# A change to a kernel

A Trainium2 kernel in Tile for eight cores. Each change is traced through the code before it is run; then its result is given, and at the end why.

## The inputs

From the reference program:

~~~python
kernel_name = 'mk_flamingo_gated_d1_seqx_r4_2bcc33'
~~~

The reference program's inputs, by name, type and shape, before any split over the cores:

~~~text
x: bfloat16 [8, 256, 512]
ctx_2048: bfloat16 [8, 256, 512]
mask_Bx1x2048_fk1: bfloat16 [8, 1, 512]
g_xattn: bfloat16 [1]
g_ffn: bfloat16 [1]
L0_xattn_Wq: bfloat16 [256, 256]
L0_xattn_bq: bfloat16 [256]
L0_xattn_Wk: bfloat16 [256, 256]
L0_xattn_bk: bfloat16 [256]
L0_xattn_Wv: bfloat16 [256, 256]
L0_xattn_bv: bfloat16 [256]
L0_ffn_Wr: bfloat16 [32, 512]
L0_ffn_U: bfloat16 [32, 512, 16]
L0_ffn_V: bfloat16 [32, 16, 512]
L0_ffn_attr: bfloat16 [32, 32]
L0_ffn_Wa: bfloat16 [1, 32]
~~~

## The kernel

This version passes the check below.

~~~python
from concourse import bass, mybir
from concourse.libnrt import PhysicalAddress
from concourse.masks import make_identity
from concourse.replica_groups import get_dma_mask_from_physical
import concourse.tile as tile
F32 = mybir.dt.float32
BF16 = mybir.dt.bfloat16
ALU = mybir.AluOpType
ACTF = mybir.ActivationFunctionType
ET = mybir.EngineType
AX = mybir.AxisListType
R8 = ("core_a", "core_b", "hbm")
T = 512
EPS = 1e-5
LIM_K, LIM_Q = 450.0, 200.0
def input_shard_spec():
    return {
        "x": (R8, None, None),
        "ctx_2048": (R8, None, None),
        "mask_Bx1x2048_fk1": (R8, None, None),
    }
def logical_to_phys(logical, node):
    for k in range(128):
        pa = PhysicalAddress.from_phys(k, node_id=node)
        if pa.to_logical() == logical:
            return pa
    raise AssertionError(logical)
def kernel(tc: tile.TileContext, ins: dict, outs: list) -> None:
    nc = tc.nc
    x_d, c_d, m_d = ins["x"], ins["ctx_2048"], ins["mask_Bx1x2048_fk1"]
    out = outs[0]
    V, G, S, P = nc.vector, nc.gpsimd, nc.scalar, nc.tensor
    FG = [(0, 128), (128, 64), (192, 64)]
    with (
        tc.sbuf_pool(name="const", bufs=1) as cp,
        tc.sbuf_pool(name="work", bufs=2) as wp,
        tc.sbuf_pool(name="epool", bufs=16) as ep,
        tc.psum_pool(name="ps_s", bufs=3) as ps_s,
        tc.psum_pool(name="ps_acc", bufs=1) as ps_acc,
        tc.psum_pool(name="ps_w", bufs=1) as ps_w,
    ):
        x_sb = cp.tile([128, 2, T], BF16, name="x_sb")
        ctx_sb = cp.tile([128, 2, T], BF16, name="ctx_sb")
        w_sb = cp.tile([128, 3, 2, 256], BF16, name="w_sb")
        bpad = cp.tile([1, 2, 16, 32], BF16, name="bpad")
        ident = cp.tile([128, 128], BF16, name="ident")
        ones = cp.tile([128, 128], BF16, name="ones")
        wT = cp.tile([128, 2, 2, 16, 32], BF16, name="wT")
        eps_t = cp.tile([128, 1], F32, name="eps_t")
        ones_t = cp.tile([128, 128], BF16, name="ones_t")
        bones = cp.tile([128, 4], BF16, name="bones")
        lim = cp.tile([128, 2], F32, name="lim")
        mhalf = cp.tile([128, 1], F32, name="mhalf")
        mone = cp.tile([128, 4], F32, name="mone")
        bvb = cp.tile([128, 256], BF16, name="bvb")
        msk = cp.tile([128, 4], BF16, name="msk")
        gg = cp.tile([128, 2], BF16, name="gg")
        wr_sb = cp.tile([32, T], BF16, name="wr_sb")
        attr_sb = cp.tile([32, 32], BF16, name="attr_sb")
        wa_sb = cp.tile([32, 1], BF16, name="wa_sb")
        with tc.manual_schedule(engines={ET.DVE, ET.Activation, ET.Pool, ET.SP}):
            nc.sync.dma_start(out=x_sb[:, 0], in_=x_d[0, 0:128, :])
            S.dma_start(out=x_sb[:, 1], in_=x_d[0, 128:256, :])
            V.memset(ones[:], 1.0)
            V.memset(bpad[:], 0.0)
            G.affine_select(ident[:], ones[:], [[-1, 128]], ALU.is_equal, 0.0, base=0, channel_multiplier=1)
            nc.sync.dma_start(out=w_sb[:, 0], in_=ins["L0_xattn_Wk"].rearrange("(a p) c -> p a c", p=128))
            S.dma_start(out=w_sb[:, 1], in_=ins["L0_xattn_Wq"].rearrange("(a p) c -> p a c", p=128))
            nc.sync.dma_start(out=ctx_sb[:], in_=c_d[0].rearrange("(a p) t -> p a t", p=128))
            V.memset(eps_t[:], EPS)
            V.memset(wT[:], 0.0)
            S.dma_start(out=bpad[:, 0, :, 0:16], in_=ins["L0_xattn_bk"].rearrange("(o h d) -> o h d", o=1, d=16))
            S.preload_act_table_set("natural_log_exp_and_others")
            nc.sync.dma_start(out=bpad[:, 1, :, 0:16], in_=ins["L0_xattn_bq"].rearrange("(o h d) -> o h d", o=1, d=16))
            nc.sync.dma_start(out=w_sb[:, 2], in_=ins["L0_xattn_Wv"].rearrange("(a p) c -> p a c", p=128))
            V.memset(bpad[:, 0, :, 16:17], 1.0)
            V.memset(bpad[:, 1, :, 17:18], 999424.0)
            V.memset(ones_t[:], 1.0 / T)
            V.memset(lim[:, 0:1], LIM_K)
            V.memset(lim[:, 1:2], LIM_Q)
            V.memset(mhalf[:], -0.5)
            G.memset(mone[:], -1.0)
            G.dma_start(out=msk[:], in_=m_d[0, 0].rearrange("(p c) -> p c", c=4))
            G.dma_start(out=gg[:, 0:1], in_=ins["g_xattn"].rearrange("(o c) -> o c", o=1).broadcast_to([128, 1]))
            G.dma_start(out=gg[:, 1:2], in_=ins["g_ffn"].rearrange("(o c) -> o c", o=1).broadcast_to([128, 1]))
            G.dma_start(out=bvb[:], in_=ins["L0_xattn_bv"].rearrange("(o c) -> o c", o=1).broadcast_to([128, 256]))
            nc.sync.dma_start(out=wr_sb[:], in_=ins["L0_ffn_Wr"][:, :])
            nc.sync.dma_start(out=attr_sb[:], in_=ins["L0_ffn_attr"][:, :])
            nc.sync.dma_start(out=wa_sb[:], in_=ins["L0_ffn_Wa"].rearrange("o a -> a o"))
        u_sb = cp.tile([128, 32, 64], BF16, name="u_sb")
        v_sb = cp.tile([128, 4, T], BF16, name="v_sb")
        st = cp.tile([128, 2, V.BN_STATS_DIM], F32, name="st")
        mv = cp.tile([128, 2, 2], F32, name="mv")
        rstd = cp.tile([128, 2], F32, name="rstd")
        wvT = cp.tile([128, 2, 256], BF16, name="wvT")
        bias = cp.tile([128, 8], F32, name="bias")
        kT = cp.tile([128, 4, T], BF16, name="kT")
        qT = cp.tile([128, 4, T], BF16, name="qT")
        vaug = cp.tile([128, 4, 16, 17], BF16, name="vaug")
        def w_half(wi, o, pool, tag, act=False):
            pt = pool.tile([128, 2, 128], BF16, name="pt", tag=tag)
            for a in range(2):
                P.transpose(pt[:, a], w_sb[:, wi, o, a * 128 : (a + 1) * 128], ident[:])
            dst = wT[:, wi, :, 8 * o : 8 * o + 8, 0:16]
            src = pt[:].rearrange("p a (h d) -> p a h d", d=16)
            if wi == 0:
                V.tensor_copy(dst, src)
                return
            for a in range(2):
                if act:
                    S.activation(dst[:, a], src[:, a], ACTF.Copy, scale=rstd[:, a : a + 1])
                else:
                    V.tensor_scalar(dst[:, a], src[:, a], rstd[:, a : a + 1], None, ALU.mult)
        def project(i, which, pool, tag, act=False):
            src = ctx_sb if which == 0 else xc
            dst = kT if which == 0 else qT
            pp = pool.tile([128, T], F32, name="pp", tag=tag)
            for a in range(2):
                P.matmul(
                    pp[:],
                    wT[:, which, a].rearrange("p h d -> p (h d)")[:, i * 128 : (i + 1) * 128],
                    src[:, a],
                    start=a == 0,
                    stop=a == 1,
                )
            kq[i, which] = pp
            if act is not None:
                evac_kq(i, which, act)
        kq = {}
        sqk = {}
        okc, okn = {}, {}
        accs = {}
        unopened = set()
        def acc_of(i):
            if i not in accs:
                accs[i] = ps_acc.tile([128, T], F32, name="acc", tag="acc")
                unopened.add(i)
            return accs[i]
        def opens(i):
            if i in unopened:
                unopened.remove(i)
                return True
            return False
        def square(i, which, eng):
            t = cp.tile([128, T], BF16, name=f"sqk{which}{i}")
            src = (kT if which == 0 else qT)[:, i]
            eng.tensor_tensor(t[:], src, src, ALU.mult)
            sqk[i, which] = t
        def check_norms(i0):
            k = i0 // 2
            ch = acc_of(k)[:, 272:336].rearrange("p (w i c j) -> p w i c j", w=2, i=2, c=4)
            for w in range(2):
                for i in range(2):
                    for c in range(4):
                        P.matmul(
                            ch[:, w, i, c],
                            sqk[i0 + i, w][:, c * 128 : (c + 1) * 128],
                            bones[:],
                            start=opens(k),
                            stop=True,
                            skip_group_check=True,
                        )
            mx = cp.tile([128, 2], F32, name=f"mx{i0}")
            V.tensor_reduce(mx[:], ch.rearrange("p w i c j -> p w (i c j)"), AX.X, ALU.max)
            okc[i0] = cp.tile([128, 2], BF16, name=f"okc{i0}")
            V.tensor_tensor(okc[i0][:], mx[:], lim[:], ALU.is_le)
        def count_ok(i0):
            cn = accs[i0 // 2][0:1, 336:337]
            for w in range(2):
                P.matmul(
                    cn, okc[i0][:, w : w + 1], ones[:, 0:1], start=False, stop=w == 1, skip_group_check=True
                )
            okn[i0] = cp.tile([1, 1], mybir.dt.int32, name=f"okn{i0}")
            V.tensor_copy(okn[i0][:], cn)
        def evac_kq(i, which, act):
            pp = kq.pop((i, which))
            dst = kT if which == 0 else qT
            o = dst[:, i].rearrange("k (c p) -> k c p", c=4)
            r = pp[:].rearrange("k (p c) -> k c p", c=4)
            b = bias[:, 4 * which + i : 4 * which + i + 1]
            if act == "split":
                S.activation(o[:, 0:2], r[:, 0:2], ACTF.Identity, bias=b)
                V.tensor_scalar(o[:, 2:4], r[:, 2:4], b, None, ALU.add)
            elif act:
                S.activation(o, r, ACTF.Identity, bias=b)
            else:
                V.tensor_scalar(o, r, b, None, ALU.add)
        def v_weights(pool, tag):
            pt = pool.tile([128, 2, 256], BF16, name="ptv", tag=tag)
            for a in range(2):
                for o in range(2):
                    P.transpose(pt[:, a, o * 128 : (o + 1) * 128], w_sb[:, 2, o, a * 128 : (a + 1) * 128], ident[:])
            V.tensor_copy(wvT[:], pt[:])
        bvm = cp.tile([128, 4, 256], BF16, name="bvm")
        def v_half(h, pool, tag):
            pp = pool.tile([128, 2, 256], F32, name="ppv", tag=tag)
            for c in (2 * h, 2 * h + 1):
                for a in range(2):
                    P.matmul(
                        pp[:, c % 2],
                        ctx_sb[:, a].rearrange("k (p c) -> k c p", c=4)[:, c],
                        wvT[:, a],
                        start=a == 0,
                        stop=a == 1,
                    )
            for c in (2 * h, 2 * h + 1):
                V.scalar_tensor_tensor(
                    vaug[:, c, :, 0:16],
                    pp[:, c % 2].rearrange("p (h d) -> p h d", d=16),
                    msk[:, c : c + 1],
                    bvm[:, c].rearrange("p (h d) -> p h d", d=16),
                    ALU.mult,
                    ALU.add,
                )
        tg = cp.tile([128, 2], F32, name="tg")
        itmg = cp.tile([128, 4], F32, name="itmg")
        tmz = cp.tile([128, 4], F32, name="tmz")
        def gate_exp():
            S.activation(tg[:], gg[:], ACTF.Exp, scale=2.0)
        def gates():
            G.tensor_scalar(tg[:], tg[:], 1.0, None, ALU.add)
            G.tensor_tensor(tg[:], tg[:], mone[:, 0:2], ALU.pow)
            G.tensor_scalar(tg[:], tg[:], -2.0, 1.0, ALU.mult, ALU.add)
            G.tensor_scalar(itmg[:], msk[:], tg[:, 0:1], None, ALU.mult)
            G.tensor_scalar(tmz[:], itmg[:], 0.0, 1e-30, ALU.is_equal, ALU.mult)
            G.tensor_tensor(itmg[:], itmg[:], tmz[:], ALU.add)
            G.tensor_tensor(itmg[:], itmg[:], mone[:], ALU.pow)
        xc = cp.tile([128, 2, T], BF16, name="xc")
        xcT = cp.tile([128, 4, 256], BF16, name="xcT")
        wrr = cp.tile([128, 4, 32], BF16, name="wrr")
        wrT = cp.tile([128, 4, 34], BF16, name="wrT")
        G.memset(wrT[:, :, 32], 1.0 / T)
        G.memset(wrT[:, :, 33], -1.0 / T)
        aw = cp.tile([128, 32], F32, name="aw")
        def prep_x():
            pt = ps_w.tile([128, 2, 4, 128], BF16, name="ptx", tag="w")
            for a in range(2):
                for c in range(4):
                    P.transpose(pt[:, a, c], xc[:, a].rearrange("k (p c) -> k c p", c=4)[:, c], ident[:])
            for a in range(2):
                V.tensor_copy(xcT[:, :, a * 128 : (a + 1) * 128], pt[:, a])
        def prep_router():
            pt = acc_of(0)[:, 340:500].rearrange("p (c s) -> p c s", c=5)
            for c in range(4):
                P.matmul(
                    pt[:, c],
                    wr_sb[:].rearrange("k (p c) -> k c p", c=4)[:, c],
                    ident[0:32, 0:32],
                    start=opens(0),
                    stop=True,
                    skip_group_check=True,
                )
            P.matmul(pt[0:32, 4], attr_sb[:], ident[0:32, 0:32], start=False, stop=True, skip_group_check=True)
            V.tensor_copy(wrr[:], pt[:, 0:4])
            atT = cp.tile([32, 32], BF16, name="atT")
            V.tensor_copy(atT[:], pt[0:32, 4])
            war = cp.tile([32, 128], BF16, name="war")
            V.tensor_copy(war[:], wa_sb[:].broadcast_to([32, 128]))
            router_in.extend([war, atT])
        router_in = []
        def prep_attr():
            war, atT = router_in
            pz = accs[1][:, 340:404].rearrange("p (w s) -> p w s", w=2)
            P.matmul(pz[:, 0], war[:], atT[:], start=False, stop=True, skip_group_check=True)
            for c in range(4):
                P.matmul(pz[:, 1], ones_t[:], wrr[:, c], start=False, stop=c == 3, skip_group_check=True)
            awl = cp.tile([128, 32], F32, name="awl")
            V.tensor_copy(awl[:], pz[:, 0])
            V.tensor_tensor(
                wrT[:, :, 0:32], wrr[:], pz[:, 1].unsqueeze(1).broadcast_to([128, 4, 32]), ALU.subtract
            )
            S.activation(aw[:], awl[:], ACTF.Exp, scale=-1.0)
        def router_gate():
            V.tensor_scalar(aw[:], aw[:], 1.0, None, ALU.add)
            V.reciprocal(aw[:], aw[:])
        uc = cp.tile([128, 4, T], BF16, name="uc")
        um = cp.tile([128, T], BF16, name="um")
        def u_view(c):
            return u_sb[:, :, c * 16 : (c + 1) * 16].rearrange("p s r -> p r s")
        um_ps = []
        def prep_um(half):
            if half == 0:
                um_ps.append(ps_w.tile([128, T], F32, name="pm", tag="w"))
            pm = um_ps[0]
            for c in (2 * half, 2 * half + 1):
                P.matmul(pm[:].rearrange("p (r s) -> p r s", r=16), ones_t[:], u_view(c), start=c == 0, stop=c == 3)
            if half == 1:
                V.tensor_copy(um[:], pm[:])
        def prep_u(c):
            G.tensor_tensor(
                uc[:, c].rearrange("p (r s) -> p r s", r=16),
                u_view(c),
                um[:].rearrange("p (r s) -> p r s", r=16),
                ALU.subtract,
            )
        at_t = [cp.tile([128, 4, n], BF16, name=f"at{g}") for g, (lo, n) in enumerate(FG)]
        x2_t = [cp.tile([128, 4, n], BF16, name=f"x2_{g}") for g, (lo, n) in enumerate(FG)]
        sq_t = [cp.tile([128, 4, n], BF16, name=f"sq{g}") for g, (lo, n) in enumerate(FG)]
        GRP = [(0, 0), (0, 64), (1, 0), (2, 0)]
        lands = [cp.tile([128, 8, T * n // 128], BF16, name=f"land{g}") for g, (lo, n) in enumerate(FG)]
        with tc.collective(
            replica_groups=[list(range(8))], shared_outs=[l[:] for l in lands], sems=3
        ) as cc:
            es = {}
            tail = {}
            def burst(n, hold=False, pre=0, pairs=(0, 1)):
                i, c = divmod(n, 4)
                held = None
                for pair in pairs:
                    sp = ps_s.tile([128, 2, T], F32, name="sp", tag="sp")
                    if pair == pairs[0]:
                        for _ in range(pre):
                            P.matmul(sp[:, 0], ident[:], x_sb[:, 0], start=True, stop=True)
                    for jj in range(2):
                        j = pair * 2 + jj
                        P.matmul(
                            sp[:, jj],
                            kT[32 * j : 32 * j + 32, i, c * 128 : (c + 1) * 128],
                            qT[32 * j : 32 * j + 32, i, :],
                            start=True,
                            stop=True,
                        )
                    e = ep.tile([128, 2, T], BF16, name="e")
                    es[n, pair] = e
                    def act(e=e, sp=sp):
                        S.activation(e[:], sp[:], ACTF.Exp, scale=0.25)
                    if hold and pair == 1:
                        held = act
                    else:
                        act()
                return held
            def pv(n, pair):
                i, c = divmod(n, 4)
                e = es.pop((n, pair))
                av = acc_of(i)[:, 0:272].rearrange("p (c h e) -> p c h e", c=4, h=4)
                for jj in range(2):
                    j = pair * 2 + jj
                    for tcn in range(4):
                        P.matmul(
                            av[:, tcn, j],
                            e[:, jj, tcn * 128 : (tcn + 1) * 128],
                            vaug[:, c, 4 * i + j],
                            start=opens(i),
                            stop=pair == 1 and c == 3 and jj == 1 and tcn == 3,
                            skip_group_check=True,
                        )
            def normalise(i, last):
                g, off = GRP[i]
                av = accs[i][:, 0:272].rearrange("p (c h e) -> p c h e", c=4, h=4)
                at = at_t[g][:, :, off : off + 64]
                r = wp.tile([128, 4, 4], F32, name="r")
                V.scalar_tensor_tensor(
                    r[:], av[:, :, :, 16], 1e-36, itmg[:].unsqueeze(2).broadcast_to([128, 4, 4]), ALU.max, ALU.mult
                )
                V.reciprocal(r[:], r[:])
                V.tensor_tensor(
                    at.rearrange("p c (h d) -> p c h d", d=16),
                    av[:, :, :, 0:16],
                    r[:].unsqueeze(3).broadcast_to([128, 4, 4, 16]),
                    ALU.mult,
                )
                if i >= 2:
                    add_x(i)
            def add_x(i):
                g, off = GRP[i]
                at, x2, sq = (t[:, :, off : off + 64] for t in (at_t[g], x2_t[g], sq_t[g]))
                E = V if i >= 1 else G
                E.tensor_tensor(x2, at, xcT[:, :, 64 * i : 64 * i + 64], ALU.add)
                E = G if i == 0 else V
                E.tensor_tensor(sq, x2, x2, ALU.mult)
            def exact_max(i0):
                mrow = cp.tile([1, 2, T], BF16, name=f"mrow{i0}")
                for i in range(2):
                    nc.sync.dma_start(
                        out=mrow[:, i].rearrange("o (c p) -> o c p", c=4),
                        in_=m_d[0].rearrange("o (p c) -> o c p", c=4),
                    )
                V.tensor_scalar(mrow[:], mrow[:], 1.0, None, ALU.subtract)
                for j in range(4):
                    nc.sync.dma_start(out=kT[32 * j + 17 : 32 * j + 18, i0 : i0 + 2], in_=mrow[:])
                nm = cp.tile([128, 4, 8], BF16, name=f"nm{i0}")
                mxr = cp.tile([128, 1], F32, name=f"mxr{i0}")
                for h in range(8):
                    i, j = i0 + h // 4, h % 4
                    for c in range(4):
                        sp = ps_w.tile([128, T], F32, name="spm", tag="w")
                        P.matmul(
                            sp[:],
                            qT[32 * j : 32 * j + 32, i, c * 128 : (c + 1) * 128],
                            kT[32 * j : 32 * j + 32, i, :],
                            start=True,
                            stop=True,
                        )
                        V.tensor_reduce(mxr[:], sp[:], AX.X, ALU.max)
                        V.tensor_scalar(nm[:, c, h : h + 1], mxr[:], -1.0, None, ALU.mult)
                nt = ps_w.tile([8, 4, 128], BF16, name="nt", tag="w")
                for c in range(4):
                    P.transpose(nt[:, c], nm[:, c], ident[:])
                nms = cp.tile([8, T], BF16, name=f"nms{i0}")
                V.tensor_copy(nms[:], nt[:].rearrange("h c p -> h (c p)"))
                for h in range(8):
                    i, j = i0 + h // 4, h % 4
                    nc.sync.dma_start(out=qT[32 * j + 16 : 32 * j + 17, i], in_=nms[h : h + 1, :])
                for n in range(4 * i0, max(es)[0] + 1):
                    i, c = divmod(n, 4)
                    for pair in range(2):
                        if (n, pair) not in es:
                            continue
                        e = es[n, pair]
                        for jj in range(2):
                            j = pair * 2 + jj
                            sp = ps_w.tile([128, T], F32, name="spr", tag="w")
                            P.matmul(
                                sp[:],
                                kT[32 * j : 32 * j + 32, i, c * 128 : (c + 1) * 128],
                                qT[32 * j : 32 * j + 32, i, :],
                                start=True,
                                stop=True,
                            )
                            sps = wp.tile([128, T], F32, name="sps")
                            V.tensor_copy(sps[:], sp[:])
                            S.activation(e[:, jj], sps[:], ACTF.Exp, scale=0.25)
            def guard(i0):
                assert all((n, pair) in es for n in range(4 * i0, max(es)[0]) for pair in range(2))
                engines = [ET.PE, ET.DVE, ET.Activation, ET.SP]
                ok = nc.values_load(okn[i0][:], engines=engines, min_val=0, max_val=256)
                with tc.If(ok < 256, preferred_fallthrough_block=False):
                    exact_max(i0)
            def ffn(g):
                lo, n = FG[g]
                last = g == 2
                hv = 128 // n
                w = T // hv
                at, x2, sq = at_t[g], x2_t[g], sq_t[g]
                def bank(shape, nm):
                    if last or g == 0 and nm == "y":
                        return ps_s.tile(shape, F32, name=nm, tag="sp")
                    return ps_w.tile(shape, F32, name=nm, tag="w")
                def score(dst, t, rhs, fresh):
                    for c in range(4):
                        for a in range(hv):
                            P.matmul(
                                dst[a * n : a * n + n], t[:, c], rhs(c), start=c == 0 and not fresh, stop=c == 3,
                                skip_group_check=True,
                            )
                def attn_back(dst, start):
                    pw = 128 // hv
                    for a in range(hv):
                        for c in range(4):
                            P.matmul(
                                dst[a * n : a * n + n].rearrange("k (p c) -> k c p", c=4)[:, c],
                                at[:, c],
                                ident[:, a * pw : a * pw + pw],
                                start=start and c == 0,
                                stop=not start and c == 3,
                                skip_group_check=True,
                            )
                def x_back(dst):
                    for a in range(hv):
                        P.matmul(
                            dst[a * n : a * n + n],
                            ident[:, lo % 128 : lo % 128 + n],
                            x_sb[:, lo // 128, a * w : a * w + w],
                            start=True,
                            stop=False,
                            skip_group_check=True,
                        )
                if last:
                    st3 = bank([128, 2, T], "stl")
                    stt, sst = st3[:, 0], st3[:, 1]
                    hub = bank([128, T], "hub")[:]
                else:
                    stt = sst = accs[1 + g][:, 408:443]
                sc, ss = stt[:, 0:34], sst[:, 34:35]
                if last:
                    hu = hub[:, 192:448].rearrange("k (m t) -> k m t", m=4)
                score(sc, x2, lambda c: wrT[:, c], not last)
                score(ss, sq, lambda c: ones_t[:, 0:1], not last)
                if not last:
                    scs = wp.tile([128, 35], F32, name=f"scs{g}")
                    V.tensor_copy(scs[:], stt[:, 0:35])
                    sc, ss = scs[:, 0:34], scs[:, 34:35]
                def hidden(hu, ms=range(4)):
                    for m in ms:
                        for c in range(4):
                            P.matmul(
                                hu[:, m],
                                uc[:, c, m * 128 : (m + 1) * 128],
                                x2[:, c],
                                start=c == 0,
                                stop=c == 3,
                            )
                if last:
                    hidden(hu)
                rs = wp.tile([128, 1], F32, name=f"rs{g}")
                vb = wp.tile([128, 1], F32, name=f"vb{g}")
                m8 = wp.tile([128, 8], F32, name=f"m8{g}")
                if last:
                    mm = wp.tile([128, 2], F32, name=f"mm{g}")
                    V.tensor_copy(mm[:], sc[:, 32:34])
                    V.max(m8[:], sc[:, 0:32])
                    V.tensor_scalar(vb[:], mm[:, 0:1], mm[:, 1:2], EPS, ALU.mult, ALU.add)
                    S.activation(rs[:], ss, ACTF.Ln, bias=vb[:])
                    S.activation(rs[:], rs[:], ACTF.Exp, scale=-0.5)
                else:
                    V.tensor_scalar(vb[:], sc[:, 32:33], sc[:, 33:34], EPS, ALU.mult, ALU.add)
                    V.max(m8[:], sc[:, 0:32])
                    V.tensor_tensor(vb[:], vb[:], ss, ALU.add)
                    G.tensor_tensor(rs[:], vb[:], mhalf[:], ALU.pow)
                sc = sc[:, 0:32]
                d = wp.tile([128, 32], F32, name=f"d{g}")
                V.tensor_scalar(d[:], sc, m8[:, 0:1], None, ALU.subtract)
                if not last:
                    yield
                p = wp.tile([128, 32], F32, name=f"p{g}")
                z = wp.tile([128, 1], F32, name=f"z{g}")
                S.activation(p[:], d[:], ACTF.Exp, scale=rs[:], accum_out=z[:])
                if last:
                    yield
                hus = wp.tile([128, 4, n], BF16, name=f"hus{g}")
                if last:
                    V.tensor_copy(hus[:], hu)
                    gx = hub[:, 448 : 448 + n]
                    xa = ps_acc.tile([128, w], F32, name="xa", tag="acc")[:]
                    x_back(xa)
                    attn_back(xa, False)
                    xs = wp.tile([128, w], F32, name=f"xs{g}")
                    S.copy(xs[:], xa)
                mp = wp.tile([128, 4, 32], BF16, name=f"mp{g}")
                s2 = wp.tile([128, 1], F32, name=f"s2{g}")
                ga = wp.tile([128, 1], F32, name=f"ga{g}")
                junk = wp.tile([128, 32], F32, name=f"junk{g}")
                hg = wp.tile([128, 4, n], BF16, name=f"hg{g}")
                V.scalar_tensor_tensor(
                    mp[:],
                    sc.unsqueeze(1).broadcast_to([128, 4, 32]),
                    m8[:, 1:2],
                    p[:].unsqueeze(1).broadcast_to([128, 4, 32]),
                    ALU.is_ge,
                    ALU.mult,
                    accum_out=s2[:],
                )
                def weigh():
                    V.scalar_tensor_tensor(junk[:], mp[:, 0], 4.0, aw[:], ALU.mult, ALU.mult, accum_out=ga[:])
                    V.scalar_tensor_tensor(rr[:], z[:], 4e-8, s2[:], ALU.mult, ALU.add)
                def expand(src):
                    P.matmul(
                        gx,
                        src[0:n].rearrange("k q s -> k (q s)"),
                        ident[0:n, 0:n],
                        start=True,
                        stop=True,
                        skip_group_check=True,
                    )
                    if last:
                        weigh()
                    V.tensor_tensor(hg[:], gx.unsqueeze(1).broadcast_to([128, 4, n]), hus[:], ALU.mult)
                rr = wp.tile([128, 1], F32, name=f"rr{g}")
                co = wp.tile([128, 1], F32, name=f"co{g}")
                rt = wp.tile([128, 1], F32, name=f"rt{g}")
                if last:
                    expand(mp)
                else:
                    weigh()
                V.reciprocal(rr[:], rr[:])
                V.scalar_tensor_tensor(rt[:], rs[:], tg[:, 1:2], rr[:], ALU.mult, ALU.mult)
                V.scalar_tensor_tensor(co[:], ga[:], 0.8, rr[:], ALU.mult, ALU.mult)
                V.scalar_tensor_tensor(co[:], co[:], 3.6, rt[:], ALU.add, ALU.mult)
                if not last:
                    mpc = wp.tile([128, 4, 32], BF16, name=f"mpc{g}")
                    V.tensor_scalar(mpc[:], mp[:], co[:], None, ALU.mult)
                    yield
                    if g == 0:
                        hu = bank([128, 4, n], "hu")[:]
                        hidden(hu, (0, 1))
                        yield
                        hidden(hu, (2, 3))
                    else:
                        hu = bank([128, 4, n], "hu")[:]
                        hidden(hu)
                    V.tensor_copy(hus[:], hu)
                    yield
                    gx = bank([128, n], "gx")[:]
                    expand(mpc)
                    yield
                y = bank([128, w], "y")[:]
                yo = lands[g][:, 0]
                if not last:
                    x_back(y)
                    attn_back(y, False)
                    yield
                for m in range(4):
                    for a in range(hv):
                        P.matmul(
                            y[a * n : a * n + n],
                            hg[:, m],
                            v_sb[:, m, a * w : a * w + w],
                            start=last and m == 0,
                            stop=m == 3,
                            skip_group_check=True,
                        )
                if last:
                    V.scalar_tensor_tensor(yo, y, co[:], xs[:], ALU.mult, ALU.add)
                else:
                    S.copy(yo, y)
                send(g, yo)
            def send(g, yo):
                lo, n = FG[g]
                hv = 128 // n
                sem = cc.sems[g]
                for arm in tc.SwitchCoreId([ET.Pool, ET.SP], n=128):
                    base = arm.logical - arm.logical % 8
                    rank = arm.logical % 8
                    pas = [logical_to_phys(base + r, arm.node_id_4) for r in range(8)]
                    masks = [get_dma_mask_from_physical(pa.phys, pas[0].phys) for pa in pas]
                    if rank:
                        cc.remote_dma(
                            lands[g][:, rank],
                            yo,
                            remote_sem=sem,
                            pid=pas[0].pnc,
                            routing_id=pas[0].rid,
                            dma_engine_mask=masks[rank],
                        )
                    else:
                        if g == 0:
                            cc.wait_entry_barrier(synchronizes=[l[:] for l in lands])
                        cc.wait_inc(sem, sum(bin(m).count("1") for m in masks[1:]), acquire=[lands[g][:]])
                        store(g, out[0:8, lo : lo + n, :], lands[g][:, 0:8])
            def store(g, dst, src):
                n = FG[g][1]
                if n == 128:
                    nc.sync.dma_start(out=dst.rearrange("b t h -> t b h"), in_=src)
                    return
                for a in range(2):
                    nc.sync.dma_start(
                        out=dst[:, :, a * 256 : a * 256 + 256].rearrange("b t h -> t b h"),
                        in_=src[a * n : a * n + n],
                    )
            with tc.manual_schedule(engines={ET.PE, ET.DVE, ET.Activation, ET.Pool}):
                warm = ps_w.tile([128, T], F32, name="warm", tag="w")
                def warm_up(k):
                    for _ in range(k):
                        P.matmul(warm[:, 0:128], ones[:], ones[:], start=True, stop=True)
                warm_up(26)
                G.memset(u_sb[:, 0, 0:1], 0.0)
                nc.sync.dma_start(out=u_sb[:], in_=ins["L0_ffn_U"].rearrange("s (p c) r -> p s (c r)", c=4))
                for qq in range(4):
                    nc.sync.dma_start(
                        out=v_sb[32 * qq : 32 * qq + 32],
                        in_=ins["L0_ffn_V"].rearrange("s (m q) h -> q s m h", q=4)[qq],
                    )
                V.bn_stats(st[:, 0], x_sb[:, 0])
                V.bn_stats(st[:, 1], x_sb[:, 1])
                for a in range(2):
                    V.bn_aggr(mv[:, a], st[:, a : a + 1])
                S.activation(rstd[:], mv[:, :, 1], ACTF.Ln, bias=eps_t[:])
                S.activation(rstd[:], rstd[:], ACTF.Exp, scale=-0.5)
                w_half(0, 0, ps_s, "sp")
                for a in range(2):
                    V.tensor_scalar(xc[:, a], x_sb[:, a], mv[:, a, 0:1], None, ALU.subtract)
                w_half(1, 0, ps_s, "sp", act=True)
                warm_up(6)
                bps = ps_acc.tile([128, 8], F32, name="bps", tag="acc")
                for w in range(2):
                    for n in range(4):
                        P.matmul(
                            bps[:, 4 * w + n : 4 * w + n + 1],
                            bpad[:, w].rearrange("o h d -> o (h d)")[:, n * 128 : (n + 1) * 128],
                            ones[0:1, 0:1],
                            start=True,
                            stop=True,
                        )
                V.tensor_copy(bias[:], bps[:])
                project(0, 0, ps_s, "sp", act=False)
                project(0, 1, ps_s, "sp", act=True)
                project(1, 0, ps_w, "w")
                gate_exp()
                project(1, 1, ps_acc, "acc")
                for c in range(4):
                    G.tensor_copy(vaug[:, c, :, 16], msk[:, c : c + 1].broadcast_to([128, 16]))
                G.affine_select(bones[:], ones[:, 0:4], [[-32, 4]], ALU.is_ge, 0.0, base=0, channel_multiplier=1)
                G.affine_select(bones[:], bones[:], [[32, 4]], ALU.is_ge, 0.0, base=15, channel_multiplier=-1)
                burst(0)
                v_weights(ps_s, "sp")
                w_half(0, 1, ps_w, "w")
                w_half(1, 1, ps_acc, "acc")
                for c in range(4):
                    V.tensor_scalar(bvm[:, c], bvb[:], msk[:, c : c + 1], None, ALU.mult)
                def vh(h):
                    return lambda: v_half(h, (ps_w, ps_acc)[h], ("w", "acc")[h])
                def dummy(k):
                    wd = ps_w.tile([128, T], F32, name="wd", tag="w")
                    for _ in range(k):
                        P.matmul(wd[:], ident[:], x_sb[:, 0], start=True, stop=True)
                gens = {}
                def step(g):
                    def run():
                        if g not in gens:
                            gens[g] = ffn(g)
                        next(gens[g], None)
                    return run
                def proj(i, w):
                    return lambda: project(i, w, ps_w, "w")
                def u(c):
                    return lambda: prep_u(c)
                def sqr(i, w, eng):
                    return lambda: square(i, w, eng)
                def warm_acc(k):
                    def run():
                        for _ in range(k):
                            P.matmul(
                                accs[max(accs)][:, 408:512], ident[:], x_sb[:, 0, 0:104], start=False, stop=True,
                                skip_group_check=True,
                            )
                    return run
                def um_half(h):
                    return lambda: prep_um(h)
                def norm(i):
                    return lambda: normalise(i, i == 3)
                def ax(i):
                    return lambda: add_x(i)
                def count(i0):
                    return lambda: count_ok(i0)
                def fall(i0):
                    return lambda: guard(i0)
                def norms(i0):
                    return lambda: check_norms(i0)
                def b(n, *pairs):
                    return lambda: burst(n, pairs=pairs or (0, 1))
                def av(n, *pairs):
                    def run():
                        for pair in pairs or (0, 1):
                            pv(n, pair)
                    return run
                def held(n):
                    return lambda: tail.update(held=burst(n, hold=True))
                def release():
                    tail.pop("held")()
                program = [
                    [b(1), vh(0), vh(1), sqr(0, 0, G), sqr(0, 1, G), sqr(1, 0, G), sqr(1, 1, G)],
                    [b(2), proj(2, 0), sqr(2, 0, V), gates],
                    [b(3), norms(0), proj(2, 1), sqr(2, 1, G)],
                    [b(4), count(0), proj(3, 0), sqr(3, 0, V)],
                    [b(5), fall(0)],
                    [b(6), um_half(0), um_half(1), u(0), prep_router, proj(3, 1), sqr(3, 1, V)],
                    [b(7), prep_x, av(0), av(1), av(2)],
                    [b(8), av(3), norm(0), av(4), prep_attr, u(1)],
                    [b(9), av(5), router_gate, ax(0), u(2), u(3), av(6), av(7), norm(1), ax(1)],
                    [b(10), norms(2)],
                    [b(11), count(2), step(0), fall(2), step(0)],
                    [b(12), step(0), av(8), av(9)],
                    [b(13), av(10), av(11), norm(2)],
                    [b(14), step(0), step(1)],
                    [b(15), step(0), step(1), step(0), step(0), av(12), av(13), step(1), av(14), av(15), norm(3)],
                    [step(1), step(2), step(1), step(1), step(2)],
                ]
                for slot in program:
                    for f in slot:
                        f()
~~~

## The check

Each version is built for the chip and then run in the instruction-level simulator with its race detector on. The run must end, and the outputs must be finite and agree with the reference within bounds. A version can fail by a data race, a semaphore race, a deadlock, NaN or inf, wrong values, a read of memory that it has not written, or a refusal by the build. The simulator fills memory that was never written with NaN and refuses most reads of bytes that still belong to an earlier tile. Tile gives a tile its slot at its first write; tiles of one tag take their slots in the order in which the code first writes them, while other ready work may be reordered; a deadlock over slots is found when the kernel is built.

## Change 1, to the kernel above

~~~diff
--- before.py
+++ after.py
@@ -741,11 +741,11 @@
                     [b(1), vh(0), vh(1), sqr(0, 0, G), sqr(0, 1, G), sqr(1, 0, G), sqr(1, 1, G)],
                     [b(2), proj(2, 0), sqr(2, 0, V), gates],
                     [b(3), norms(0), proj(2, 1), sqr(2, 1, G)],
-                    [b(4), count(0), proj(3, 0), sqr(3, 0, V)],
+                    [b(4), count(0), um_half(0)],
                     [b(5), fall(0)],
-                    [b(6), um_half(0), um_half(1), u(0), prep_router, proj(3, 1), sqr(3, 1, V)],
-                    [b(7), prep_x, av(0), av(1), av(2)],
-                    [b(8), av(3), norm(0), av(4), prep_attr, u(1)],
+                    [b(6), um_half(1), u(0), prep_router, av(0), proj(3, 0), sqr(3, 0, V)],
+                    [b(7), prep_x, av(1), av(2), av(3), norm(0)],
+                    [b(8), proj(3, 1), sqr(3, 1, V), av(4), prep_attr, u(1)],
                     [b(9), av(5), router_gate, ax(0), u(2), u(3), av(6), av(7), norm(1), ax(1)],
                     [b(10), norms(2)],
                     [b(11), count(2), step(0), fall(2), step(0)],
~~~

### Trace

1. Hunks, in order.
   - Slot of `b(4)`: `proj(3, 0), sqr(3, 0, V)` leave and `um_half(0)` enters (pool `ps_w`, tag "w", tile `pm`).
   - Slot of `b(5)`: unchanged, `fall(0)`.
   - Slot of `b(6)`: loses `um_half(0)`, `proj(3, 1)` and `sqr(3, 1, V)`; keeps `um_half(1), u(0), prep_router`; gains `av(0), proj(3, 0), sqr(3, 0, V)` (`es`, `accs[0]`, tag "w", `kT`).
   - Slot of `b(7)`: `av(0)` leaves, `av(3), norm(0)` enter.
   - Slot of `b(8)`: loses `av(3), norm(0)`; gains `proj(3, 1), sqr(3, 1, V)` (tag "w", `qT`).

2. `um_half(0)` alone in the slot of `b(4)`. It runs `um_ps.append(ps_w.tile([128, T], F32, name="pm", tag="w"))`, then c = 0 and c = 1 into `pm`, with `start=c == 0, stop=c == 3`. The group stays open. `um_half(1)` later writes c = 2 and 3 into the same `um_ps[0]`, and `V.tensor_copy(um[:], pm[:])` is its last access. The earlier holder of the tag is `proj(2, 1)`, evacuated by its own `evac_kq`, so `pm` does get its slot. The inputs are there: `u_sb` is loaded whole by the DMA ahead of the program, and `ones_t` is set by memset.

3. Who touches tag "w" while `pm` is live? `ps_w` has `bufs=1`, so the tag has one slot. Program order between the halves is `b(5)`, `fall(0)`, `b(6)`.
   - `b(5)` and `b(6)` take `sp` tiles from `ps_s`, tag "sp", so they do not compete.
   - `fall(0)` calls `guard(0)`, which traces `exact_max(0)` under `tc.If(ok < 256, ...)`.
   - Inside it, for h = 0, c = 0: `sp = ps_w.tile([128, T], F32, name="spm", tag="w")`, followed by a matmul that writes it. That first write asks for the single slot.
   - The same repeats up to h = 7, c = 3 (32 `spm` tiles), then `nt`, then the `spr` tiles, all on tag "w".

4. Can `pm` give the slot up first? Its release needs all its accessors, the c = 2, 3 matmuls and the copy to `um` among them. Those are traced after the If. PE and DVE are listed in `manual_schedule(engines={ET.PE, ET.DVE, ...})`, so their instructions keep the written order; the If is also one discrete unit for scheduling. So `spm` waits for the release of `pm`, and that release waits for instructions behind the If on PE and DVE. This is a cycle.

5. Does the If being skipped at run time save it? For inputs with all norms within limits the body would not execute. The slot allocation, however, is made over the traced instructions when the kernel is built, and `exact_max` is traced unconditionally in Python. The waiting `spm` write exists in the schedule whatever `okn[0]` holds, so the cycle does not depend on data.

6. Was there such an overlap before the change? `um_half(0), um_half(1)` stood together after `fall(0)`, with nothing on tag "w" between them. At `fall(0)` the last "w" tile was the one of `proj(3, 0)`, already evacuated. At `fall(2)` only `step(0)` has begun: its `stt` lies in `accs[1]` and the generator yields before any `bank(...)` call, so no "w" tile is open there. The overlap is new.

7. Projections of i = 3. `proj(3, 0)` now follows `um_half(1)`, and `proj(3, 1)` comes in the slot of `b(8)`, after `prep_x`. Each "w" tile there is evacuated before the next is written. First readers of the results are `norms(2)` in the slot of `b(10)` and `b(12)`; both come later. `sqk[3, 0]` and `sqk[3, 1]` exist by then. No fault.

8. `av(0)` earlier. `es` holds (0..6, both pairs) when it pops n = 0. The guard's `assert all(...)` ran before any pop, in the slot of `b(5)`, and holds for n = 0..4. At most 14 `e` tiles are live at that pop; after `b(7)` the count is again 14, under `bufs=16`. `exact_max(0)` rewrites `es` before `av(0)`, so the corrected exponentials are read.

9. `norm(0)` earlier. `av(0)` to `av(3)` complete accumulator 0 before it, and `prep_router`, which reads `accs[0]`, is earlier too. `acc_of(1)` is first written by `av(4)` in the slot of `b(8)`, after both; `prep_attr` follows and finds `accs[1]`. `xcT` matters only to `ax(0)`, still later. These moves are sound.

10. Weighing: the one fault is `pm` held across `fall(0)` on a single-slot tag, certain on every schedule because the engines are manually ordered. It is met at build, before any value could go wrong. The forecast is a slot deadlock between `pm` and `spm`.

Verdict before the run: it deadlocks (chance of passing: 3 in 100).

### Result

The version deadlocked.

~~~text
concourse.bass_interp.DeadlockException: Deadlock detected!
Tile spm_463 (needed by I-452, BassTileConditionalBlock from kernel.py::427) is waiting for a slot of tag 'w' of pool 'ps_w' (bufs=1); all of that tag's slots are held by pm_426.
If the tiles on a line above must be live at the same time, raise bufs= for their tag or give some of them another tag.
Core 0, ins I-727, InstMatmult from kernel.py::316 deadlocked waiting for instruction I-602, InstDMACopy from kernel.py::403 to complete in instruction I-727
Core 0, ins I-727, InstMatmult from kernel.py::316 deadlocked waiting for instruction I-457, InstDMACopy from kernel.py::380 to complete in instruction I-727
Core 0, ins I-727, InstMatmult from kernel.py::316 deadlocked waiting for instruction I-452, BassTileConditionalBlock from kernel.py::427 to start in instruction I-727
Core 0, ins I-728, InstMatmult from kernel.py::316 deadlocked waiting for instruction I-603, InstDMACopy from kernel.py::403 to complete in instruction I-728
Core 0, ins I-728, InstMatmult from kernel.py::316 deadlocked waiting for instruction I-458, InstDMACopy from kernel.py::380 to complete in instruction I-728
Core 0, ins I-728, InstMatmult from kernel.py::316 deadlocked waiting for instruction I-727, InstMatmult from kernel.py::316 to start in instruction I-728
Core 0, ins I-730, InstActivation from kernel.py::326 deadlocked waiting for instruction I-728, InstMatmult from kernel.py::316 to complete in instruction I-730
Core 0, ins I-730, InstActivation from kernel.py::326 deadlocked waiting for instruction I-727, InstMatmult from kernel.py::316 to complete in instruction I-730
Core 0, ins I-730, InstActivation from kernel.py::326 deadlocked waiting for instruction I-452, BassTileConditionalBlock from kernel.py::427 to start in instruction I-730
Core 0, ins I-732, InstMatmult from kernel.py::316 deadlocked waiting for instruction I-604, InstDMACo
~~~

## Trying a fix

Steps 3 and 4 found this. The message's holder `pm_426` is the tile of `um_half(0)`; the claimant `spm_463`, needed by I-452, the conditional block, is the `spm` of `exact_max(0)`. `ps_w` has bufs=1, so `um_half(0)` must follow `fall(0)`. The message is cut.

~~~diff
--- before.py
+++ after.py
@@ -742,6 +742,6 @@
                     [b(2), proj(2, 0), sqr(2, 0, V), gates],
                     [b(3), norms(0), proj(2, 1), sqr(2, 1, G)],
-                    [b(4), count(0), um_half(0)],
-                    [b(5), fall(0)],
+                    [b(4), count(0)],
+                    [b(5), fall(0), um_half(0)],
                     [b(6), um_half(1), u(0), prep_router, av(0), proj(3, 0), sqr(3, 0, V)],
                     [b(7), prep_x, av(1), av(2), av(3), norm(0)],
~~~

Now `pm` is first written behind the If, and only `b(6)`, on tag "sp", stands between its halves. At `fall(0)` the last "w" tile is that of `proj(2, 1)`, already evacuated. The moved projections, `av` and `norm(0)` stay as changed; `e` tiles peak at 14 of 16 around them, and `accs[1]` opens after `norm(0)`. A second fault hidden by the build deadlock is possible but none is seen, so a pass is likely. Chance of passing: 93 in 100.

The patched version passed the check.

The passing run confirms that `um_half(0)` behind `fall(0)` removes the cycle and that the other moves hold with it; it was not run on a chip, and the moves were not tested singly. The patch cures the fault, and gives up only the first half ahead of `fall(0)`. "`um_half(0)` must follow `fall(0)`" is too strong: both halves before it, in the slot of `b(4)`, would also free `pm` in time by the code.

## Why change 1 failed

The deciding rule is that a tile holds its slot until its last access, and in this kernel a tag has as many slots as its pool's `bufs`. It comes from `bufs=1` and from the message. The If's run-time outcome plays no part, because the slot is sought at build. Before the change both halves stood together after `fall(0)`, so `pm` was never held across the block.

On a chip. The build stops while the instructions are being ordered, so no program exists and nothing reaches a chip.

The trace in hindsight. Steps 3 and 4 decided it. The 32 `spm` tiles (8 times 4), the 14 live `e` tiles and the assert over n = 0..4 recount correctly.

Two side statements are false. Step 7: "First readers of the results are `norms(2)`"; `sqr(3, 0, V)` and `sqr(3, 1, V)` read `kT` and `qT` of i = 3 first. Step 9: "`xcT` matters only to `ax(0)`"; `add_x` also reads it in `ax(1)` and, through `normalise`, for i = 2 and 3. All these reads come after the writes.

The message settles step 5: the conditional block itself waits. The other moves, which steps 7 to 9 call sound, ran to the end in the patched version and passed together.

To carry over. When a change spreads a tile's accesses over program slots, list every first write of the same tag traced between its first and last access, bodies under `tc.If` included. Where such a write finds all `bufs` slots held, and every tile that holds one has an access left that must come after that write, the wait is a cycle, found at build; with `bufs=1` one such write is enough.
